# Final layer normalisation moved from GpSimd to VectorE, with per-layer weight staging and an eps tile

A Trainium2 kernel in raw Bass, reviewed for correctness before it was run.

## The reference

~~~python
import numpy as np
import jax
import jax.numpy as jnp
def _softmax(x, axis=-1):
    return jax.nn.softmax(x, axis=axis)
def _gelu(x):
    return jax.nn.gelu(x, approximate=True)
def _silu(x):
    return jax.nn.silu(x)
def _sigmoid(x):
    return jax.nn.sigmoid(x)
def _layernorm(x, axis=-1, eps=1e-05):
    m = jnp.mean(x, axis=axis, keepdims=True)
    v = jnp.var(x, axis=axis, keepdims=True)
    return (x - m) / jnp.sqrt(v + eps)
def _scatter_add(tgt, idx, src, axis=0):
    return tgt.at[idx].add(src)
def _segment_sum(src, seg, n):
    return jax.ops.segment_sum(src, seg, n)
kernel_name = 'mk_adj_resnorm_d1_adj_r2_e16536'
def setup_inputs(seed: int=0):
    np.random.seed(seed)
    _w = jnp.asarray
    def _rec_inputs():
        import jax
        import jax.numpy as jnp
        _gk = jax.random.key(seed)
        x = -0.0002928 + 1 * jax.random.normal(jax.random.fold_in(_gk, 1), (2048, 256), jnp.float32)
        _a = jax.random.bernoulli(jax.random.fold_in(_gk, 2), 0.00390625, (2048, 2048))
        _a = jnp.logical_or(_a, jnp.swapaxes(_a, -1, -2))
        _a = jnp.logical_or(_a, jnp.eye(2048, dtype=bool))
        _af = _a.astype(jnp.float32)
        adj = _af
        return (x, adj)
    x, adj = _rec_inputs()
    def _L0_gnn_setup():
        import jax, jax.numpy as jnp
        import numpy as np
        N = 4096
        D = 256
        L = 2
        NEG_SLOPE = 0.01
        def _gat_layer(x, W, adj):
            proj = x @ W
            Wh, Ws = jnp.split(proj, 2, axis=-1)
            scores = Wh @ Ws.T
            a = jax.nn.softmax(scores, axis=-1) * adj
            out = a @ Wh
            out = out + x
            return jax.nn.leaky_relu(out, NEG_SLOPE)
        key = jax.random.key(seed)
        k1, k2, k3 = jax.random.split(key, 3)
        inputs = jax.random.normal(k1, (N, D), dtype=jnp.float32)
        adj = jax.random.randint(k2, (N, N), 0, 2).astype(jnp.float32)
        W_stack = jax.random.normal(k3, (L, D, 2 * D), dtype=jnp.float32) * (1.0 / np.sqrt(D))
        return {'inputs': inputs, 'adj': adj, 'W_stack': W_stack}
    _L0_gnn_all = _L0_gnn_setup()
    _L0_gnn_in = {k: v for k, v in _L0_gnn_all.items() if k in ('W_stack',)}
    del _L0_gnn_all
    return {'x': x, 'adj': adj, 'L0_gnn_W_stack': _L0_gnn_in['W_stack']}
def reference(x, adj, L0_gnn_W_stack):
    import jax
    import jax.numpy as jnp
    def _L0_gnn_ref(inputs, adj, W_stack):
        import jax, jax.numpy as jnp
        import numpy as np
        N = 4096
        D = 256
        L = 2
        NEG_SLOPE = 0.01
        def _gat_layer(x, W, adj):
            proj = x @ W
            Wh, Ws = jnp.split(proj, 2, axis=-1)
            scores = Wh @ Ws.T
            a = jax.nn.softmax(scores, axis=-1) * adj
            out = a @ Wh
            out = out + x
            return jax.nn.leaky_relu(out, NEG_SLOPE)
        x = inputs
        for l in range(W_stack.shape[0]):
            x = _gat_layer(x, W_stack[l], adj)
        return x
    x = _layernorm(x + _L0_gnn_ref(x, adj, L0_gnn_W_stack), axis=-1)
    return x
_drawn_inputs = setup_inputs
def setup_inputs(seed=0):
    import zlib
    import numpy as np
    out = dict(_drawn_inputs(seed))
    spreads = {}
    factors = {}
    for name, (base, spread) in spreads.items():
        noise = np.random.default_rng([zlib.crc32(name.encode()), seed]).standard_normal(out[name].shape)
        drawn = base * np.exp(spread * noise) if base else spread * noise
        out[name] = jnp.asarray(drawn.astype(out[name].dtype))
    for name, factor in factors.items():
        out[name] = (out[name] * factor).astype(out[name].dtype)
    return out
~~~

## The kernel before

This version passed the check below.

~~~python
from contextlib import ExitStack
import concourse.bass as bass
from concourse import mybir
F32 = mybir.dt.float32
F32R = mybir.dt.float32r
ALU = mybir.AluOpType
ACT = mybir.ActivationFunctionType
AX_X = mybir.AxisListType.X
P = 128
BANK = 512
NEG_SLOPE = 0.01
EPS = 1e-05
def gat_resnorm_kernel(nc: bass.Bass, x: bass.AP, adj: bass.AP, W: bass.AP, out: bass.AP):
    N, D = x.shape
    L = W.shape[0]
    T = N // P
    K = D // P
    C = N // BANK
    Q = C
    JB = BANK // P
    TP_BANKS = 3
    BANK_OF_GROUP = [q % TP_BANKS for q in range(Q)]
    assert K == 2 and C == 4 and T % 2 == 0 and T >= 8 and 2 * D == BANK
    x_dram = x.rearrange("(t p) d -> t p d", p=P)
    adj_dram = adj.rearrange("(t p) n -> t p n", p=P)
    out_dram = out.rearrange("(t p) d -> t p d", p=P)
    w_dram = W.rearrange("l (k p) c -> l p k c", p=P)
    with ExitStack() as ctx:
        def sb(name, shape, dt=F32):
            return ctx.enter_context(nc.sbuf_tensor(name, shape, dt))
        def sem(name):
            return ctx.enter_context(nc.semaphore(name))
        scores = ctx.enter_context(nc.psum_tensor("scores", [P, C, BANK], F32))
        tp = ctx.enter_context(nc.psum_tensor("tp", [P, TP_BANKS, BANK], F32))
        pv = ctx.enter_context(nc.psum_tensor("pv", [P, BANK], F32))
        ident = sb("ident", [P, P])
        w_raw = sb("w_raw", [P, K, 2 * D])
        w_hi = sb("w_hi", [P, L, K, 2 * D], F32R)
        w_lo = sb("w_lo", [P, L, K, 2 * D], F32R)
        x_all = sb("x_all", [P, L, T, D])
        x_stage = sb("x_stage", [P, 2, D])
        xT_hi = sb("xT_hi", [P, 2, K, P], F32R)
        xT_lo = sb("xT_lo", [P, 2, K, P], F32R)
        proj = sb("proj", [P, 2, 2 * D])
        wh = sb("wh", [P, T, 2 * D], F32R)
        whT = sb("whT", [P, T, K, P])
        whT_hi = sb("whT_hi", [P, 2, K, P], F32R)
        whT_lo = sb("whT_lo", [P, 2, K, P], F32R)
        wsT_hi = sb("wsT_hi", [P, K, N], F32R)
        wsT_lo = sb("wsT_lo", [P, K, N], F32R)
        adj_sb = sb("adj_sb", [P, 2, N])
        probs = sb("probs", [P, 2, N])
        probsT_hi = sb("probsT_hi", [P, Q, BANK], F32R)
        probsT_lo = sb("probsT_lo", [P, Q, BANK], F32R)
        bank_max = sb("bank_max", [P, 2, C])
        neg_max = sb("neg_max", [P, 2])
        row_sum = sb("row_sum", [P, 2])
        inv_sum = sb("inv_sum", [P, 2])
        pv_lo = sb("pv_lo", [P, 2, D])
        pv_res = sb("pv_res", [P, 2, D])
        pv_sum = sb("pv_sum", [P, 2, D])
        x_last = sb("x_last", [P, 2, D])
        resid = sb("resid", [P, 2, D])
        stats = sb("stats", [P, 2, nc.vector.BN_STATS_DIM])
        mean_var = sb("mean_var", [P, 2, 2])
        var_eps = sb("var_eps", [P, 2])
        inv_std = sb("inv_std", [P, 2])
        minus_half = sb("minus_half", [P, 1])
        normed = sb("normed", [P, 2, D])
        w_loaded = sem("w_loaded")
        x_loaded = [sem("x_loaded0"), sem("x_loaded1")]
        adj_loaded = [sem("adj_loaded0"), sem("adj_loaded1")]
        out_stored = [sem("out_stored0"), sem("out_stored1")]
        consts_ready = sem("consts_ready")
        w_hi_ready = sem("w_hi_ready")
        w_split = sem("w_split")
        x_staged = sem("x_staged")
        xT_ready = sem("xT_ready")
        xT_hi_ready = sem("xT_hi_ready")
        xT_split = sem("xT_split")
        proj_ready = sem("proj_ready")
        proj_copied = sem("proj_copied")
        wh_hi_ready = sem("wh_hi_ready")
        wh_split = sem("wh_split")
        wT_ready = sem("wT_ready")
        wsT_hi_ready = sem("wsT_hi_ready")
        wT_split = sem("wT_split")
        whT_hi_ready = sem("whT_hi_ready")
        whT_split = sem("whT_split")
        scores_ready = sem("scores_ready")
        bank_max_ready = sem("bank_max_ready")
        neg_max_ready = sem("neg_max_ready")
        probs_ready = sem("probs_ready")
        inv_sum_ready = sem("inv_sum_ready")
        masked = sem("masked")
        probsT_ready = sem("probsT_ready")
        probsT_hi_ready = sem("probsT_hi_ready")
        probsT_split = sem("probsT_split")
        pv_ready = sem("pv_ready")
        pv_lo_ready = sem("pv_lo_ready")
        pv_res_ready = sem("pv_res_ready")
        pv_sum_ready = sem("pv_sum_ready")
        x_next_ready = sem("x_next_ready")
        resid_ready = sem("resid_ready")
        stats_ready = sem("stats_ready")
        mean_var_ready = sem("mean_var_ready")
        var_eps_ready = sem("var_eps_ready")
        inv_std_ready = sem("inv_std_ready")
        normed_ready = sem("normed_ready")
        block = ctx.enter_context(nc.Block())
        @block.sync
        def _(sp):
            def load_x(t, b):
                sp.dma_start(x_all[:, 0, t, :], x_dram[t]).then_inc(x_loaded[b], 16)
            def load_adj(t, b):
                sp.dma_start(adj_sb[:, b, :], adj_dram[t]).then_inc(adj_loaded[b], 16)
            def store_out(t, b):
                sp.wait_ge(normed_ready, t + 1)
                sp.dma_start(out_dram[t], normed[:, b, :]).then_inc(out_stored[b], 16)
            load_x(0, 0)
            load_x(1, 1)
            with sp.Fori(1, T // 2) as u:
                for b in range(2):
                    sp.wait_ge(x_staged, 2 * u + b - 1)
                    load_x(2 * u + b, b)
            load_adj(0, 0)
            load_adj(1, 1)
            with sp.Fori(1, T // 2) as u:
                for b in range(2):
                    sp.wait_ge(masked, C * (2 * u + b - 1))
                    load_adj(2 * u + b, b)
            for b in range(2):
                sp.wait_ge(masked, C * (T + b - 1))
                load_adj(b, b)
            for b in range(2):
                sp.wait_ge(masked, C * (T + b + 1))
                load_adj(2 + b, b)
            with sp.Fori(2, T // 2) as u:
                for b in range(2):
                    sp.wait_ge(masked, C * (T + 2 * u + b - 1))
                    load_adj(2 * u + b, b)
                    store_out(2 * u + b - 4, b)
            for t in range(T - 4, T):
                store_out(t, t % 2)
            for b in range(2):
                sp.wait_ge(out_stored[b], 16 * (T // 2))
        @block.gpsimd
        def _(pool):
            nc.gpsimd.memset(ident[:], 0.0).then_inc(consts_ready, 1)
            pool.wait_ge(consts_ready, 1)
            nc.gpsimd.affine_select(out=ident[:], in_=ident[:], compare_op=ALU.not_equal, fill=1.0,
                                    base=0, pattern=[[-1, P]], channel_multiplier=1).then_inc(consts_ready, 1)
            nc.gpsimd.memset(minus_half[:], -0.5).then_inc(consts_ready, 1)
            def stage_x(l, t, b, reuse):
                g = l * T + t
                if l == 0:
                    pool.wait_ge(x_loaded[b], 16 * ((t - b) // 2 + 1) if isinstance(t, int) else 8 * (t - b) + 16)
                else:
                    pool.wait_ge(x_next_ready, t + 1)
                if reuse:
                    pool.wait_ge(xT_ready, g - 1)
                nc.gpsimd.tensor_copy(x_stage[:, b, :], x_all[:, l, t, :]).then_inc(x_staged, 1)
            def add_x(l, t, b):
                g = l * T + t
                pool.wait_ge(pv_lo_ready, g + 1)
                nc.gpsimd.tensor_tensor(pv_res[:, b, :], pv_lo[:, b, :], x_all[:, l, t, :],
                                        ALU.add).then_inc(pv_res_ready, 1)
            def add_resid(t, b, reuse):
                pool.wait_ge(x_next_ready, T * (L - 1) + t + 1)
                if reuse:
                    pool.wait_ge(normed_ready, t - 1)
                nc.gpsimd.tensor_tensor(resid[:, b, :], x_last[:, b, :], x_all[:, 0, t, :],
                                        ALU.add).then_inc(resid_ready, 1)
            def normalise(t, b, reuse):
                pool.wait_ge(mean_var_ready, t + 1)
                nc.gpsimd.tensor_scalar(var_eps[:, b:b + 1], mean_var[:, b, 1:2], EPS, None,
                                        ALU.add).then_inc(var_eps_ready, 1)
                pool.wait_ge(var_eps_ready, t + 1)
                nc.gpsimd.tensor_tensor(inv_std[:, b:b + 1], var_eps[:, b:b + 1], minus_half[:],
                                        ALU.pow).then_inc(inv_std_ready, 1)
                pool.wait_ge(inv_std_ready, t + 1)
                if reuse:
                    pool.wait_ge(out_stored[b], 8 * (t - b))
                nc.gpsimd.tensor_scalar(normed[:, b, :], resid[:, b, :], mean_var[:, b, 0:1],
                                        inv_std[:, b:b + 1], ALU.subtract, ALU.mult).then_inc(normed_ready, 1)
            for l in range(L):
                last = l == L - 1
                stage_x(l, 0, 0, l > 0)
                stage_x(l, 1, 1, l > 0)
                with pool.Fori(1, T // 2) as u:
                    for b in range(2):
                        stage_x(l, 2 * u + b, b, True)
                if not last:
                    with pool.Fori(0, T // 2) as u:
                        for b in range(2):
                            add_x(l, 2 * u + b, b)
                else:
                    add_x(l, 0, 0)
                    add_resid(0, 0, False)
                    add_x(l, 1, 1)
                    add_resid(1, 1, False)
                    normalise(0, 0, False)
                    add_x(l, 2, 0)
                    add_resid(2, 0, True)
                    normalise(1, 1, False)
                    add_x(l, 3, 1)
                    add_resid(3, 1, True)
                    normalise(2, 0, True)
                    with pool.Fori(2, T // 2) as u:
                        for b in range(2):
                            add_x(l, 2 * u + b, b)
                            add_resid(2 * u + b, b, True)
                            normalise(2 * u + b - 1, 1 - b, True)
                    normalise(T - 1, 1, True)
        @block.scalar
        def _(act):
            for l in range(L):
                if l > 0:
                    act.wait_ge(w_split, l)
                act.dma_start(w_raw[:], w_dram[l]).then_inc(w_loaded, 16)
                if l == 0:
                    continue
            def proj_evac(l, t, b, reuse, tail):
                g = l * T + t
                act.wait_ge(proj_ready, g + 1)
                if reuse:
                    act.wait_ge(wT_ready, g - 1)
                    act.wait_ge(wh_split, g - 1)
                nc.scalar.copy(proj[:, b, :], scores[:, b, :]).then_inc(proj_copied, 1)
            def xT_evac(l, t, b, reuse):
                g = l * T + t
                act.wait_ge(xT_ready, g + 1)
                if reuse:
                    act.wait_ge(proj_ready, g - 1)
                nc.scalar.copy(xT_hi[:, b, :, :], tp[:, b, 0:D].rearrange("p (k i) -> p k i", k=K)
                               ).then_inc(xT_hi_ready, 1)
            def wT_evac(l, t, b):
                g = l * T + t
                act.wait_ge(wT_ready, g + 1)
                nc.scalar.copy(wsT_hi[:, :, bass.ts(t, P)],
                               scores[:, 2 + b, D:2 * D].rearrange("p (k i) -> p k i", k=K)
                               ).then_inc(wsT_hi_ready, 1)
            def scale_pv_lo(l, t, b):
                g = l * T + t
                act.wait_ge(pv_ready, g + 1)
                act.wait_ge(inv_sum_ready, g + 1)
                nc.scalar.activation(pv_lo[:, b, :], pv[:, D:2 * D], ACT.Copy,
                                     scale=inv_sum[:, b:b + 1]).then_inc(pv_lo_ready, 1)
            def probsT_round(l, t, q):
                act.wait_ge(probsT_ready, Q * (l * T + t) + q + 1)
                nc.scalar.copy(probsT_hi[:, q, :], tp[:, BANK_OF_GROUP[q], :]).then_inc(probsT_hi_ready, 1)
            def exponentials(l, t, b):
                g = l * T + t
                act.wait_ge(neg_max_ready, g + 1)
                nc.scalar.activation(probs[:, b, :], scores[:, :, :].rearrange("p c n -> p (c n)"), ACT.Exp,
                                     bias=neg_max[:, b:b + 1], accum_out=row_sum[:, b:b + 1]
                                     ).then_inc(probs_ready, 1)
            for l in range(L):
                again = l > 0
                xT_evac(l, 0, 0, again)
                xT_evac(l, 1, 1, again)
                proj_evac(l, 0, 0, again, False)
                xT_evac(l, 2, 0, True)
                proj_evac(l, 1, 1, again, False)
                wT_evac(l, 0, 0)
                with act.Fori(1, T // 2 - 1) as u:
                    for b in range(2):
                        xT_evac(l, 2 * u + b + 1, 1 - b, True)
                        proj_evac(l, 2 * u + b, b, True, False)
                        wT_evac(l, 2 * u + b - 1, 1 - b)
                xT_evac(l, T - 1, 1, True)
                proj_evac(l, T - 2, 0, True, False)
                wT_evac(l, T - 3, 1)
                proj_evac(l, T - 1, 1, True, False)
                wT_evac(l, T - 2, 0)
                wT_evac(l, T - 1, 1)
                exponentials(l, 0, 0)
                for q in range(Q):
                    probsT_round(l, 0, q)
                exponentials(l, 1, 1)
                with act.Fori(1, T // 2) as u:
                    for b in range(2):
                        s = 2 * u + b
                        scale_pv_lo(l, s - 2, b)
                        for q in range(Q):
                            probsT_round(l, s - 1, q)
                        exponentials(l, s, b)
                scale_pv_lo(l, T - 2, 0)
                for q in range(Q):
                    probsT_round(l, T - 1, q)
                scale_pv_lo(l, T - 1, 1)
        @block.vector
        def _(dve):
            def split_w(l):
                dve.wait_ge(w_loaded, 16 * (l + 1))
                nc.vector.tensor_copy(w_hi[:, l, :, :], w_raw[:]).then_inc(w_hi_ready, 1)
                dve.wait_ge(w_hi_ready, l + 1)
                nc.vector.tensor_tensor(w_lo[:, l, :, :], w_raw[:], w_hi[:, l, :, :].bitcast(F32),
                                        ALU.subtract).then_inc(w_split, 1)
            def xT_rest(l, t, b):
                g = l * T + t
                dve.wait_ge(xT_hi_ready, g + 1)
                nc.vector.tensor_tensor(xT_lo[:, b, :, :], tp[:, b, 0:D].rearrange("p (k i) -> p k i", k=K),
                                        xT_hi[:, b, :, :].bitcast(F32), ALU.subtract).then_inc(xT_split, 1)
            def split_wh(l, t, b):
                g = l * T + t
                dve.wait_ge(proj_copied, g + 1)
                nc.vector.tensor_copy(wh[:, t, 0:D], proj[:, b, 0:D]).then_inc(wh_hi_ready, 1)
                dve.wait_ge(wh_hi_ready, g + 1)
                nc.vector.tensor_tensor(wh[:, t, D:2 * D], proj[:, b, 0:D], wh[:, t, 0:D].bitcast(F32),
                                        ALU.subtract).then_inc(wh_split, 1)
            def wT_rest(l, t, b):
                g = l * T + t
                dve.wait_ge(wsT_hi_ready, g + 1)
                halves = scores[:, 2 + b, :].rearrange("p (h k i) -> p h k i", h=2, k=K)
                nc.vector.tensor_copy(whT[:, t, :, :], halves[:, 0])
                nc.vector.tensor_tensor(wsT_lo[:, :, bass.ts(t, P)], halves[:, 1],
                                        wsT_hi[:, :, bass.ts(t, P)].bitcast(F32),
                                        ALU.subtract).then_inc(wT_split, 1)
            def split_whT(l, t, b, reuse):
                g = l * T + t
                if reuse:
                    dve.wait_ge(scores_ready, C * (g - 1))
                nc.vector.tensor_copy(whT_hi[:, b, :, :], whT[:, t, :, :]).then_inc(whT_hi_ready, 1)
                dve.wait_ge(whT_hi_ready, g + 1)
                nc.vector.tensor_tensor(whT_lo[:, b, :, :], whT[:, t, :, :], whT_hi[:, b, :, :].bitcast(F32),
                                        ALU.subtract).then_inc(whT_split, 1)
            def maximum(l, t, b, c):
                dve.wait_ge(scores_ready, C * (l * T + t) + c + 1)
                nc.vector.tensor_reduce(bank_max[:, b, c:c + 1], scores[:, c, :], AX_X,
                                        ALU.max).then_inc(bank_max_ready, 1)
            def negate_max(l, t, b):
                dve.wait_ge(bank_max_ready, C * (l * T + t + 1))
                nc.vector.tensor_reduce(neg_max[:, b:b + 1], bank_max[:, b, :], AX_X, ALU.max,
                                        negate=True).then_inc(neg_max_ready, 1)
            def mask(l, t, b):
                g = l * T + t
                dve.wait_ge(probs_ready, g + 1)
                dve.wait_ge(adj_loaded[b], 8 * (g - b) + 16)
                for c in range(C):
                    cols = slice(c * BANK, (c + 1) * BANK)
                    nc.vector.tensor_tensor(probs[:, b, cols], probs[:, b, cols], adj_sb[:, b, cols],
                                            ALU.mult).then_inc(masked, 1)
                nc.vector.reciprocal(inv_sum[:, b:b + 1], row_sum[:, b:b + 1]).then_inc(inv_sum_ready, 1)
            def probsT_rest(l, t, q):
                dve.wait_ge(probsT_hi_ready, Q * (l * T + t) + q + 1)
                nc.vector.tensor_tensor(probsT_lo[:, q, :], tp[:, BANK_OF_GROUP[q], :],
                                        probsT_hi[:, q, :].bitcast(F32), ALU.subtract
                                        ).then_inc(probsT_split, 1)
            def epilogue(l, t, b, reuse):
                g = l * T + t
                dve.wait_ge(pv_res_ready, g + 1)
                nc.vector.scalar_tensor_tensor(out=pv_sum[:, b, :], in0=pv[:, 0:D], scalar=inv_sum[:, b:b + 1],
                                               in1=pv_res[:, b, :], op0=ALU.mult, op1=ALU.add
                                               ).then_inc(pv_sum_ready, 1)
                dve.wait_ge(pv_sum_ready, g + 1)
                if l < L - 1:
                    dst = x_all[:, l + 1, t, :]
                else:
                    dst = x_last[:, b, :]
                    if reuse:
                        dve.wait_ge(resid_ready, t - 1)
                nc.vector.scalar_tensor_tensor(out=dst, in0=pv_sum[:, b, :], scalar=NEG_SLOPE,
                                               in1=pv_sum[:, b, :], op0=ALU.mult, op1=ALU.max
                                               ).then_inc(x_next_ready, 1)
            def statistics(t, b):
                dve.wait_ge(resid_ready, t + 1)
                nc.vector.bn_stats(stats[:, b, :], resid[:, b, :]).then_inc(stats_ready, 1)
                dve.wait_ge(stats_ready, t + 1)
                nc.vector.bn_aggr(mean_var[:, b, :], stats[:, b, :]).then_inc(mean_var_ready, 1)
            def step(l, s, b, scoring=True, finish=True, norm=True, split=True, reuse=True):
                mask(l, s - 1, 1 - b)
                if finish:
                    epilogue(l, s - 2, b, reuse)
                if split:
                    split_whT(l, s + 1, 1 - b, True)
                if scoring:
                    for c in range(C - 1):
                        maximum(l, s, b, c)
                probsT_rest(l, s - 1, 0)
                probsT_rest(l, s - 1, 1)
                if scoring:
                    maximum(l, s, b, C - 1)
                    negate_max(l, s, b)
                if norm and l == L - 1:
                    statistics(s - 2, b)
                for q in range(2, Q):
                    probsT_rest(l, s - 1, q)
            split_w(0)
            for l in range(L):
                xT_rest(l, 0, 0)
                if l == 0:
                    for later in range(1, L):
                        split_w(later)
                xT_rest(l, 1, 1)
                split_wh(l, 0, 0)
                xT_rest(l, 2, 0)
                split_wh(l, 1, 1)
                wT_rest(l, 0, 0)
                with dve.Fori(1, T // 2 - 1) as u:
                    for b in range(2):
                        xT_rest(l, 2 * u + b + 1, 1 - b)
                        split_wh(l, 2 * u + b, b)
                        wT_rest(l, 2 * u + b - 1, 1 - b)
                xT_rest(l, T - 1, 1)
                split_wh(l, T - 2, 0)
                wT_rest(l, T - 3, 1)
                split_whT(l, 0, 0, l > 0)
                split_whT(l, 1, 1, l > 0)
                split_wh(l, T - 1, 1)
                wT_rest(l, T - 2, 0)
                wT_rest(l, T - 1, 1)
                for c in range(C):
                    maximum(l, 0, 0, c)
                negate_max(l, 0, 0)
                step(l, 1, 1, finish=False, norm=False)
                step(l, 2, 0, reuse=False)
                step(l, 3, 1, reuse=False)
                with dve.Fori(2, T // 2 - 1) as u:
                    for b in range(2):
                        step(l, 2 * u + b, b)
                step(l, T - 2, 0)
                step(l, T - 1, 1, split=False)
                step(l, T, 0, scoring=False, split=False)
                epilogue(l, T - 1, 1, True)
                if l == L - 1:
                    statistics(T - 1, 1)
        @block.tensor
        def _(pe):
            def transpose_x(l, t, b, reuse):
                g = l * T + t
                pe.wait_ge(x_staged, g + 1)
                if reuse:
                    pe.wait_ge(xT_split, g - 1)
                for k in range(K):
                    mm = nc.tensor.transpose(tp[:, b, k * P:(k + 1) * P], x_stage[:, b, k * P:(k + 1) * P],
                                             ident[:])
                mm.then_inc(xT_ready, 1)
            def project(l, t, b, reuse):
                g = l * T + t
                pe.wait_ge(xT_split, g + 1)
                if reuse:
                    pe.wait_ge(proj_copied, g - 1)
                for k in range(K):
                    nc.tensor.matmul(scores[:, b, :], xT_hi[:, b, k, :], w_hi[:, l, k, :],
                                     start=(k == 0), stop=False)
                    nc.tensor.matmul(scores[:, b, :], xT_hi[:, b, k, :], w_lo[:, l, k, :],
                                     start=False, stop=False)
                    mm = nc.tensor.matmul(scores[:, b, :], xT_lo[:, b, k, :], w_hi[:, l, k, :],
                                          start=False, stop=(k == K - 1))
                mm.then_inc(proj_ready, 1)
            def transpose_w(l, t, b, reuse):
                g = l * T + t
                pe.wait_ge(proj_copied, g + 1)
                if reuse:
                    pe.wait_ge(wT_split, g - 1)
                for h in range(2 * K):
                    mm = nc.tensor.transpose(scores[:, 2 + b, h * P:(h + 1) * P],
                                             proj[:, b, h * P:(h + 1) * P], ident[:])
                mm.then_inc(wT_ready, 1)
            def score(l, t, b, c):
                for k in range(K):
                    cols = slice(c * BANK, (c + 1) * BANK)
                    nc.tensor.matmul(scores[:, c, :], whT_hi[:, b, k, :], wsT_hi[:, k, cols],
                                     start=(k == 0), stop=False)
                    nc.tensor.matmul(scores[:, c, :], whT_hi[:, b, k, :], wsT_lo[:, k, cols],
                                     start=False, stop=False)
                    mm = nc.tensor.matmul(scores[:, c, :], whT_lo[:, b, k, :], wsT_hi[:, k, cols],
                                          start=False, stop=(k == K - 1))
                mm.then_inc(scores_ready, 1)
            def transpose_probs(l, t, b, q):
                g = l * T + t
                pe.wait_ge(masked, C * g + q + 1)
                bank = BANK_OF_GROUP[q]
                if q >= TP_BANKS:
                    pe.wait_ge(probsT_split, Q * g + q - TP_BANKS + 1)
                elif not (isinstance(t, int) and g == 0):
                    held = max(r for r in range(Q) if BANK_OF_GROUP[r] == bank)
                    pe.wait_ge(probsT_split, Q * (g - 1) + held + 1)
                for j in range(JB):
                    lhs = probs[:, b, (q * JB + j) * P:(q * JB + j + 1) * P]
                    mm = nc.tensor.transpose(tp[:, bank, j * P:(j + 1) * P], lhs, ident[:])
                mm.then_inc(probsT_ready, 1)
            def weigh(l, t, q):
                g = l * T + t
                pe.wait_ge(probsT_split, Q * g + q + 1)
                if q == 0 and not (isinstance(t, int) and g == 0):
                    pe.wait_ge(pv_sum_ready, g)
                for j in range(JB):
                    first, final = q == 0 and j == 0, q == Q - 1 and j == JB - 1
                    rows = q * JB + j
                    hi, lo = (a[:, q, j * P:(j + 1) * P] for a in (probsT_hi, probsT_lo))
                    def with_lo():
                        nc.tensor.matmul(pv[:, 0:D], lo, wh[:, rows, 0:D], start=False, stop=False)
                    if final:
                        with_lo()
                    mm = nc.tensor.matmul(pv[:, :], hi, wh[:, rows, :], start=first, stop=final)
                    if not final:
                        with_lo()
                if q == Q - 1:
                    mm.then_inc(pv_ready, 1)
            def step(l, s, b):
                g = l * T + s
                pe.wait_ge(whT_split, g + 1)
                pe.wait_ge(probs_ready, g)
                for c in range(C - 1):
                    score(l, s, b, c)
                transpose_probs(l, s - 1, 1 - b, 0)
                transpose_probs(l, s - 1, 1 - b, 1)
                score(l, s, b, C - 1)
                value_rest(l, s - 1, 1 - b)
            def value_rest(l, t, b):
                transpose_probs(l, t, b, 2)
                weigh(l, t, 0)
                transpose_probs(l, t, b, 3)
                for q in range(1, Q):
                    weigh(l, t, q)
            pe.wait_ge(consts_ready, 2)
            for l in range(L):
                again = l > 0
                transpose_x(l, 0, 0, again)
                transpose_x(l, 1, 1, again)
                pe.wait_ge(w_split, l + 1)
                project(l, 0, 0, again)
                transpose_x(l, 2, 0, True)
                project(l, 1, 1, again)
                transpose_w(l, 0, 0, again)
                with pe.Fori(1, T // 2 - 1) as u:
                    for b in range(2):
                        transpose_x(l, 2 * u + b + 1, 1 - b, True)
                        project(l, 2 * u + b, b, True)
                        transpose_w(l, 2 * u + b - 1, 1 - b, True)
                transpose_x(l, T - 1, 1, True)
                project(l, T - 2, 0, True)
                transpose_w(l, T - 3, 1, True)
                project(l, T - 1, 1, True)
                transpose_w(l, T - 2, 0, True)
                transpose_w(l, T - 1, 1, True)
                pe.wait_ge(whT_split, l * T + 1)
                pe.wait_ge(wh_split, (l + 1) * T)
                pe.wait_ge(wT_split, (l + 1) * T)
                for c in range(C):
                    score(l, 0, 0, c)
                step(l, 1, 1)
                with pe.Fori(1, T // 2) as u:
                    for b in range(2):
                        step(l, 2 * u + b, b)
                transpose_probs(l, T - 1, 1, 0)
                transpose_probs(l, T - 1, 1, 1)
                value_rest(l, T - 1, 1)
_INS = ['x', 'adj', 'L0_gnn_W_stack']
_OUTS = [((2048, 256), 'float32')]
def kernel(**inputs):
    import numpy as _np
    import concourse.bacc as _bacc
    from concourse import mybir as _mybir
    from concourse.bass_utils import run_bass_kernel_spmd as _run
    nc = _bacc.Bacc("TRN2", target_bir_lowering=False, num_devices=1)
    arrays, args = {}, []
    for name in _INS:
        a = _np.ascontiguousarray(inputs[name])
        arrays[f"in_{name}_dram"] = a
        args.append(nc.dram_tensor(f"in_{name}_dram", a.shape, _mybir.dt.from_np(a.dtype), kind="ExternalInput").ap())
    for i, (shape, dtype) in enumerate(_OUTS):
        dt = _mybir.dt.from_np(_np.dtype(dtype))
        args.append(nc.dram_tensor(f"out_{i}_dram", shape, dt, kind="ExternalOutput").ap())
    gat_resnorm_kernel(nc, *args)
    r = _run(nc, [arrays], core_ids=[0])
    got = tuple(r.results[0][f"out_{i}_dram"] for i in range(len(_OUTS)))
    return got[0]
~~~

## The change

The change takes the wide normalising pass of the last layer off GpSimd and runs it on VectorE, one step behind the epilogue, so that GpSimd keeps the residual adds and the `[P, 1]` inverse standard deviation. `bn_stats` and `bn_aggr` are separated, with a `probsT_rest` between them in `step`. Each layer's weights get their own part of `w_raw` and their own load semaphore, so ScalarE issues both loads at the start without waiting for a split. The epsilon becomes a constant tile added by `tensor_tensor`.

~~~diff
--- before.py
+++ after.py
@@ -33,9 +33,9 @@
         scores = ctx.enter_context(nc.psum_tensor("scores", [P, C, BANK], F32))
         tp = ctx.enter_context(nc.psum_tensor("tp", [P, TP_BANKS, BANK], F32))
         pv = ctx.enter_context(nc.psum_tensor("pv", [P, BANK], F32))
         ident = sb("ident", [P, P])
-        w_raw = sb("w_raw", [P, K, 2 * D])
+        w_raw = sb("w_raw", [P, L, K, 2 * D])
         w_hi = sb("w_hi", [P, L, K, 2 * D], F32R)
         w_lo = sb("w_lo", [P, L, K, 2 * D], F32R)
         x_all = sb("x_all", [P, L, T, D])
         x_stage = sb("x_stage", [P, 2, D])
@@ -65,10 +65,11 @@
         mean_var = sb("mean_var", [P, 2, 2])
         var_eps = sb("var_eps", [P, 2])
         inv_std = sb("inv_std", [P, 2])
         minus_half = sb("minus_half", [P, 1])
+        eps = sb("eps", [P, 1])
         normed = sb("normed", [P, 2, D])
-        w_loaded = sem("w_loaded")
+        w_loaded = [sem(f"w_loaded{l}") for l in range(L)]
         x_loaded = [sem("x_loaded0"), sem("x_loaded1")]
         adj_loaded = [sem("adj_loaded0"), sem("adj_loaded1")]
         out_stored = [sem("out_stored0"), sem("out_stored1")]
         consts_ready = sem("consts_ready")
@@ -150,8 +151,10 @@
             pool.wait_ge(consts_ready, 1)
             nc.gpsimd.affine_select(out=ident[:], in_=ident[:], compare_op=ALU.not_equal, fill=1.0,
                                     base=0, pattern=[[-1, P]], channel_multiplier=1).then_inc(consts_ready, 1)
             nc.gpsimd.memset(minus_half[:], -0.5).then_inc(consts_ready, 1)
+            nc.gpsimd.memset(eps[:], EPS).then_inc(consts_ready, 1)
+            pool.wait_ge(consts_ready, 4)
             def stage_x(l, t, b, reuse):
                 g = l * T + t
                 if l == 0:
                     pool.wait_ge(x_loaded[b], 16 * ((t - b) // 2 + 1) if isinstance(t, int) else 8 * (t - b) + 16)
@@ -170,20 +173,15 @@
                 if reuse:
                     pool.wait_ge(normed_ready, t - 1)
                 nc.gpsimd.tensor_tensor(resid[:, b, :], x_last[:, b, :], x_all[:, 0, t, :],
                                         ALU.add).then_inc(resid_ready, 1)
-            def normalise(t, b, reuse):
+            def inverse_std(t, b):
                 pool.wait_ge(mean_var_ready, t + 1)
-                nc.gpsimd.tensor_scalar(var_eps[:, b:b + 1], mean_var[:, b, 1:2], EPS, None,
+                nc.gpsimd.tensor_tensor(var_eps[:, b:b + 1], mean_var[:, b, 1:2], eps[:],
                                         ALU.add).then_inc(var_eps_ready, 1)
                 pool.wait_ge(var_eps_ready, t + 1)
                 nc.gpsimd.tensor_tensor(inv_std[:, b:b + 1], var_eps[:, b:b + 1], minus_half[:],
                                         ALU.pow).then_inc(inv_std_ready, 1)
-                pool.wait_ge(inv_std_ready, t + 1)
-                if reuse:
-                    pool.wait_ge(out_stored[b], 8 * (t - b))
-                nc.gpsimd.tensor_scalar(normed[:, b, :], resid[:, b, :], mean_var[:, b, 0:1],
-                                        inv_std[:, b:b + 1], ALU.subtract, ALU.mult).then_inc(normed_ready, 1)
             for l in range(L):
                 last = l == L - 1
                 stage_x(l, 0, 0, l > 0)
                 stage_x(l, 1, 1, l > 0)
@@ -194,34 +192,24 @@
                     with pool.Fori(0, T // 2) as u:
                         for b in range(2):
                             add_x(l, 2 * u + b, b)
                 else:
-                    add_x(l, 0, 0)
-                    add_resid(0, 0, False)
-                    add_x(l, 1, 1)
-                    add_resid(1, 1, False)
-                    normalise(0, 0, False)
-                    add_x(l, 2, 0)
-                    add_resid(2, 0, True)
-                    normalise(1, 1, False)
-                    add_x(l, 3, 1)
-                    add_resid(3, 1, True)
-                    normalise(2, 0, True)
+                    for t in range(4):
+                        add_x(l, t, t % 2)
+                        add_resid(t, t % 2, t >= 2)
+                        if t:
+                            inverse_std(t - 1, 1 - t % 2)
                     with pool.Fori(2, T // 2) as u:
                         for b in range(2):
                             add_x(l, 2 * u + b, b)
                             add_resid(2 * u + b, b, True)
-                            normalise(2 * u + b - 1, 1 - b, True)
-                    normalise(T - 1, 1, True)
+                            inverse_std(2 * u + b - 1, 1 - b)
+                    inverse_std(T - 1, 1)
         @block.scalar
         def _(act):
             for l in range(L):
-                if l > 0:
-                    act.wait_ge(w_split, l)
-                act.dma_start(w_raw[:], w_dram[l]).then_inc(w_loaded, 16)
-                if l == 0:
-                    continue
-            def proj_evac(l, t, b, reuse, tail):
+                act.dma_start(w_raw[:, l, :, :], w_dram[l]).then_inc(w_loaded[l], 16)
+            def proj_evac(l, t, b, reuse):
                 g = l * T + t
                 act.wait_ge(proj_ready, g + 1)
                 if reuse:
                     act.wait_ge(wT_ready, g - 1)
@@ -258,21 +246,21 @@
             for l in range(L):
                 again = l > 0
                 xT_evac(l, 0, 0, again)
                 xT_evac(l, 1, 1, again)
-                proj_evac(l, 0, 0, again, False)
+                proj_evac(l, 0, 0, again)
                 xT_evac(l, 2, 0, True)
-                proj_evac(l, 1, 1, again, False)
+                proj_evac(l, 1, 1, again)
                 wT_evac(l, 0, 0)
                 with act.Fori(1, T // 2 - 1) as u:
                     for b in range(2):
                         xT_evac(l, 2 * u + b + 1, 1 - b, True)
-                        proj_evac(l, 2 * u + b, b, True, False)
+                        proj_evac(l, 2 * u + b, b, True)
                         wT_evac(l, 2 * u + b - 1, 1 - b)
                 xT_evac(l, T - 1, 1, True)
-                proj_evac(l, T - 2, 0, True, False)
+                proj_evac(l, T - 2, 0, True)
                 wT_evac(l, T - 3, 1)
-                proj_evac(l, T - 1, 1, True, False)
+                proj_evac(l, T - 1, 1, True)
                 wT_evac(l, T - 2, 0)
                 wT_evac(l, T - 1, 1)
                 exponentials(l, 0, 0)
                 for q in range(Q):
@@ -291,12 +279,12 @@
                 scale_pv_lo(l, T - 1, 1)
         @block.vector
         def _(dve):
             def split_w(l):
-                dve.wait_ge(w_loaded, 16 * (l + 1))
-                nc.vector.tensor_copy(w_hi[:, l, :, :], w_raw[:]).then_inc(w_hi_ready, 1)
+                dve.wait_ge(w_loaded[l], 16)
+                nc.vector.tensor_copy(w_hi[:, l, :, :], w_raw[:, l, :, :]).then_inc(w_hi_ready, 1)
                 dve.wait_ge(w_hi_ready, l + 1)
-                nc.vector.tensor_tensor(w_lo[:, l, :, :], w_raw[:], w_hi[:, l, :, :].bitcast(F32),
+                nc.vector.tensor_tensor(w_lo[:, l, :, :], w_raw[:, l, :, :], w_hi[:, l, :, :].bitcast(F32),
                                         ALU.subtract).then_inc(w_split, 1)
             def xT_rest(l, t, b):
                 g = l * T + t
                 dve.wait_ge(xT_hi_ready, g + 1)
@@ -365,14 +353,23 @@
                                                ).then_inc(x_next_ready, 1)
             def statistics(t, b):
                 dve.wait_ge(resid_ready, t + 1)
                 nc.vector.bn_stats(stats[:, b, :], resid[:, b, :]).then_inc(stats_ready, 1)
-                dve.wait_ge(stats_ready, t + 1)
+            def aggregate(b):
                 nc.vector.bn_aggr(mean_var[:, b, :], stats[:, b, :]).then_inc(mean_var_ready, 1)
-            def step(l, s, b, scoring=True, finish=True, norm=True, split=True, reuse=True):
+            def normalise(t, b, reuse):
+                if reuse:
+                    dve.wait_ge(out_stored[b], 8 * (t - b))
+                dve.wait_ge(inv_std_ready, t + 1)
+                nc.vector.tensor_scalar(normed[:, b, :], resid[:, b, :], mean_var[:, b, 0:1],
+                                        inv_std[:, b:b + 1], ALU.subtract, ALU.mult).then_inc(normed_ready, 1)
+            def step(l, s, b, scoring=True, finish=True, split=True):
+                first = isinstance(s, int)
                 mask(l, s - 1, 1 - b)
+                if l == L - 1 and not (first and s < 3):
+                    normalise(s - 3, 1 - b, not (first and s < 5))
                 if finish:
-                    epilogue(l, s - 2, b, reuse)
+                    epilogue(l, s - 2, b, not (first and s < 4))
                 if split:
                     split_whT(l, s + 1, 1 - b, True)
                 if scoring:
                     for c in range(C - 1):
@@ -381,12 +378,16 @@
                 probsT_rest(l, s - 1, 1)
                 if scoring:
                     maximum(l, s, b, C - 1)
                     negate_max(l, s, b)
-                if norm and l == L - 1:
+                if l == L - 1 and finish:
                     statistics(s - 2, b)
-                for q in range(2, Q):
-                    probsT_rest(l, s - 1, q)
+                    dve.wait_ge(stats_ready, s - 1)
+                    probsT_rest(l, s - 1, 2)
+                    aggregate(b)
+                else:
+                    probsT_rest(l, s - 1, 2)
+                probsT_rest(l, s - 1, 3)
             split_w(0)
             for l in range(L):
                 xT_rest(l, 0, 0)
                 if l == 0:
@@ -412,20 +413,25 @@
                 wT_rest(l, T - 1, 1)
                 for c in range(C):
                     maximum(l, 0, 0, c)
                 negate_max(l, 0, 0)
-                step(l, 1, 1, finish=False, norm=False)
-                step(l, 2, 0, reuse=False)
-                step(l, 3, 1, reuse=False)
-                with dve.Fori(2, T // 2 - 1) as u:
+                step(l, 1, 1, finish=False)
+                for t in range(2, 6):
+                    step(l, t, t % 2)
+                with dve.Fori(3, T // 2 - 1) as u:
                     for b in range(2):
                         step(l, 2 * u + b, b)
                 step(l, T - 2, 0)
                 step(l, T - 1, 1, split=False)
                 step(l, T, 0, scoring=False, split=False)
+                if l == L - 1:
+                    normalise(T - 2, 0, True)
                 epilogue(l, T - 1, 1, True)
                 if l == L - 1:
                     statistics(T - 1, 1)
+                    dve.wait_ge(stats_ready, T)
+                    aggregate(1)
+                    normalise(T - 1, 1, True)
         @block.tensor
         def _(pe):
             def transpose_x(l, t, b, reuse):
                 g = l * T + t
~~~

## The check

The check is the build for the chip, then a run in the instruction-level simulator with its race detector on. The run must end, and the outputs must be finite and agree with the reference within bounds. The ways it can end:

A. it passes
B. a data race: two accesses to the same memory (SBUF, PSUM or DRAM) that nothing orders, a PSUM bank conflict among them
C. a semaphore race: a wait that different increments can meet, or an increment or clear that is not ordered with a wait and can change what the wait sees
D. deadlock or hang: instructions wait on each other for ever, whether the build finds the cycle, the simulator stops, or the run times out
E. NaN or inf turns up in an output or on the way
F. wrong values: finite, but they differ from the reference by more than the check allows
G. a read of memory that was never written or still holds another tile's data, or an access out of bounds
H. the build refuses the kernel: no space, an operand or instruction that the hardware rules do not allow, or a check of the builder such as low-precision accumulation
I. the chip stops the program with an error

## The review, before the run

**SBUF space.** Every `sb(...)` stays open in the `ExitStack`, so the sizes add up. Bytes per partition after the change:
- `ident` 512; `w_raw`, `w_hi`, `w_lo` 3 × 8192.
- `x_all` 32768; `x_stage` 2048; `xT_hi/lo` 4096; `proj` 4096.
- `wh` 32768; `whT` 16384; `whT_hi/lo` 4096; `wsT_hi/lo` 32768.
- `adj_sb` 16384; `probs` 16384; `probsT_hi/lo` 16384.
- Six `[P, 2, D]` tiles, 12288.

The total is 215552, plus about 150 for the small tiles. The Trainium skill's SBUF page gives 224 KiB active and about 208 KiB usable after the 16 KiB descriptor scratch, which is 212992 bytes. The old version needed about 211600 and fitted with some 1.4 KB spare. `w_raw = sb("w_raw", [P, L, K, 2 * D])` adds 4096, and the new total passes the limit by about 2.7 KB. If the scratch is reserved although no DMA is issued from GpSimd here, allocation fails at build.

**Cross-engine order, VectorE against GpSimd, last layer.** In step `s`, VectorE runs `normalise(s - 3, ...)` before `epilogue(l, s - 2, ...)`. `normalise` waits `dve.wait_ge(inv_std_ready, t + 1)`.

GpSimd runs `add_x(t)`, `add_resid(t)`, then `inverse_std(t - 1, ...)`. At step 3:
- VectorE waits for `inv_std_ready >= 1`, which `inverse_std(0)` supplies.
- GpSimd reaches `inverse_std(0)` only after `add_resid(1)`, which waits `x_next_ready >= 16 + 2`.
- `x_next_ready` stands at 17: sixteen from layer 0 and one from `epilogue(0)` in step 2. The eighteenth comes from `epilogue(1)`, behind the blocked `normalise(0)`.

This is a closed cycle, and it would recur at every later step and in the tail (`normalise(T - 2)` before `epilogue(T - 1)`). The old code had no VectorE wait on `inv_std_ready`. A kernel that builds therefore hangs in layer 1.

**Weights.** `w_loaded[l]` has one DMA and one wait at 16, and each layer has its own slice of `w_raw`. Safe.

**Constants.** `consts_ready` gets four increments. GpSimd waits for 4 before reading `eps` or `minus_half`. TensorE's wait for 2 is met by `affine_select`, since the memsets follow it on the same queue. Safe.

**stats and mean_var.** `dve.wait_ge(stats_ready, s - 1)` matches tile `s - 2`. `aggregate` overwrites `mean_var[b]` for tile `s - 2` after `normalise(s - 4)` in the previous step, and that waited for `inv_std` and so for GpSimd's read. Safe.

**resid, normed and stores.** `add_resid(t)` waits `normed_ready >= t - 1`, which covers the last reader of that `resid` slot. `out_stored[b] >= 8 * (t - b)` equals 16 per earlier store in the slot. SP's `store_out(2u + b - 4)` follows a mask already done in the previous step, so these waits add no further cycle.

**inv_std and var_eps.** The slot is rewritten two tiles later, behind `mean_var_ready`, which VectorE raises after its read in `normalise`. Safe.

**PSUM.** The `scores`, `tp` and `pv` traffic keeps its old waits. `probsT_rest` for groups 2 and 3 keeps its order, with `aggregate` between them, and `aggregate` does not touch PSUM.

**Numerics.** The operations and dtypes are the same, and adding `eps` from a tile equals the old immediate. No new uninitialised read was found.

**Least trusted.** Two places: the doubled `w_raw` against the SBUF budget, and `normalise` ahead of `epilogue` in `step`. The allocation comes first, because no instruction runs if it is refused. What stays open is whether the allocator really holds the scratch back. If it does not, the cycle decides.

Chances: A 0.01, B 0.005, C 0.005, D 0.40, E 0.003, F 0.005, G 0.007, H 0.56, I 0.005.

Forecast: H

## The result

The version was refused by the build.

~~~text
AssertionError: ran out of SBUF while allocating tensor resid (dt.float32[128, 2, 256]); need 2048B, have 1248B (base=228096, top=229344)
  line 573, in kernel: gat_resnorm_kernel(nc, *args)
  line 63, in gat_resnorm_kernel: resid = sb("resid", [P, 2, D])
  line 30, in sb: return ctx.enter_context(nc.sbuf_tensor(name, shape, dt))
~~~

## The repair

A later version passed the same check. Against the failing version:

~~~diff
--- before.py
+++ after.py
@@ -35,8 +35,8 @@
         pv = ctx.enter_context(nc.psum_tensor("pv", [P, BANK], F32))
         ident = sb("ident", [P, P])
         w_raw = sb("w_raw", [P, L, K, 2 * D])
-        w_hi = sb("w_hi", [P, L, K, 2 * D], F32R)
-        w_lo = sb("w_lo", [P, L, K, 2 * D], F32R)
+        w_hi = sb("w_hi", [P, K, 2 * D], F32R)
+        w_lo = sb("w_lo", [P, K, 2 * D], F32R)
         x_all = sb("x_all", [P, L, T, D])
         x_stage = sb("x_stage", [P, 2, D])
         xT_hi = sb("xT_hi", [P, 2, K, P], F32R)
@@ -195,14 +195,14 @@
                 else:
                     for t in range(4):
                         add_x(l, t, t % 2)
-                        add_resid(t, t % 2, t >= 2)
                         if t:
                             inverse_std(t - 1, 1 - t % 2)
+                        add_resid(t, t % 2, t >= 2)
                     with pool.Fori(2, T // 2) as u:
                         for b in range(2):
                             add_x(l, 2 * u + b, b)
+                            inverse_std(2 * u + b - 1, 1 - b)
                             add_resid(2 * u + b, b, True)
-                            inverse_std(2 * u + b - 1, 1 - b)
                     inverse_std(T - 1, 1)
         @block.scalar
         def _(act):
@@ -281,9 +281,11 @@
         def _(dve):
             def split_w(l):
                 dve.wait_ge(w_loaded[l], 16)
-                nc.vector.tensor_copy(w_hi[:, l, :, :], w_raw[:, l, :, :]).then_inc(w_hi_ready, 1)
+                if l > 0:
+                    dve.wait_ge(proj_ready, l * T)
+                nc.vector.tensor_copy(w_hi[:], w_raw[:, l, :, :]).then_inc(w_hi_ready, 1)
                 dve.wait_ge(w_hi_ready, l + 1)
-                nc.vector.tensor_tensor(w_lo[:, l, :, :], w_raw[:, l, :, :], w_hi[:, l, :, :].bitcast(F32),
+                nc.vector.tensor_tensor(w_lo[:], w_raw[:, l, :, :], w_hi[:].bitcast(F32),
                                         ALU.subtract).then_inc(w_split, 1)
             def xT_rest(l, t, b):
                 g = l * T + t
@@ -390,9 +392,6 @@
             split_w(0)
             for l in range(L):
                 xT_rest(l, 0, 0)
-                if l == 0:
-                    for later in range(1, L):
-                        split_w(later)
                 xT_rest(l, 1, 1)
                 split_wh(l, 0, 0)
                 xT_rest(l, 2, 0)
@@ -411,6 +410,8 @@
                 split_wh(l, T - 1, 1)
                 wT_rest(l, T - 2, 0)
                 wT_rest(l, T - 1, 1)
+                if l < L - 1:
+                    split_w(l + 1)
                 for c in range(C):
                     maximum(l, 0, 0, c)
                 negate_max(l, 0, 0)
@@ -448,11 +449,11 @@
                 if reuse:
                     pe.wait_ge(proj_copied, g - 1)
                 for k in range(K):
-                    nc.tensor.matmul(scores[:, b, :], xT_hi[:, b, k, :], w_hi[:, l, k, :],
+                    nc.tensor.matmul(scores[:, b, :], xT_hi[:, b, k, :], w_hi[:, k, :],
                                      start=(k == 0), stop=False)
-                    nc.tensor.matmul(scores[:, b, :], xT_hi[:, b, k, :], w_lo[:, l, k, :],
+                    nc.tensor.matmul(scores[:, b, :], xT_hi[:, b, k, :], w_lo[:, k, :],
                                      start=False, stop=False)
-                    mm = nc.tensor.matmul(scores[:, b, :], xT_lo[:, b, k, :], w_hi[:, l, k, :],
+                    mm = nc.tensor.matmul(scores[:, b, :], xT_lo[:, b, k, :], w_hi[:, k, :],
                                           start=False, stop=(k == K - 1))
                 mm.then_inc(proj_ready, 1)
             def transpose_w(l, t, b, reuse):
~~~

## Which parts matter

Each of these was run through the same check:

- only the part of the repair at lines 38 to 39 (from `w_hi = sb("w_hi", [P, L, K, 2 * D], F32R)`) of the failing version: was refused by the build ("IndexError: too many indices for AP: access pattern is 3-dimensional, but 4 were indexed /   line 573, in kernel: gat_resnorm_kernel(nc, *args) /   line 280, in gat_resnorm_kernel: @block.vector")
- the repair without its part at lines 198 to 201 (from `add_resid(t, t % 2, t >= 2)`) of the failing version: deadlocked ("DeadlockException: Deadlock detected! / simulate(): machine quiescent with 22 timeline(s) still parked — deadlock: /   core 0 I-1517: parked on SemWait { wait: SyncWait { sync_type: semaphore, id: 142, ant_name: Some("inv_std_ready"), wait_mode: sem_ge_imm, wait_value: Some(1), wait_reg: None }, receive_overhead_ns: 7 }")
- the repair without its part at lines 204 to 205 (from `add_resid(2 * u + b, b, True)`) of the failing version: deadlocked ("DeadlockException: Deadlock detected! / simulate(): machine quiescent with 7 timeline(s) still parked — deadlock: /   core 0 I-1659: parked on SemWait { wait: SyncWait { sync_type: semaphore, id: 142, ant_name: Some("inv_std_ready"), wait_mode: sem_ge_reg, wait_value: None, wait_reg: Some("DVE_tmp_1656") }, receive_overhead_ns: 7 }")
- the repair without its part at lines 284 to 286 (from `nc.vector.tensor_copy(w_hi[:, l, :, :], w_raw[:, l, :, :]).then_inc(w_`) of the failing version: was refused by the build ("IndexError: too many indices for AP: access pattern is 3-dimensional, but 4 were indexed /   line 572, in kernel: gat_resnorm_kernel(nc, *args) /   line 280, in gat_resnorm_kernel: @block.vector")
- the repair without its part at lines 393 to 395 (from `if l == 0:`) of the failing version: deadlocked ("DeadlockException: Deadlock detected! / simulate(): machine quiescent with 37 timeline(s) still parked — deadlock: /   core 0 I-1947: parked on DeviceAcquire { device: Engine { engine: PE, component: WAIT_STAGE }, role: OTHER, parts: DeviceParts { mask: 65535, mode: 0 } }")
- the repair without its part at lines 414 to 455 (from `for c in range(C):`) of the failing version: was refused by the build ("IndexError: too many indices for AP: access pattern is 3-dimensional, but 4 were indexed /   line 572, in kernel: gat_resnorm_kernel(nc, *args) /   line 433, in gat_resnorm_kernel: @block.tensor")

## Why

**The refusal.** `w_raw = sb("w_raw", [P, L, K, 2 * D])` doubles `w_raw` from 4096 to 8192 bytes per partition, in a kernel with little room left.

The tensors allocated before `resid` are, in bytes per partition:
- `ident` 512; `w_raw`, `w_hi` and `w_lo` 24576; `x_all` 32768; `x_stage` 2048.
- `xT_hi` and `xT_lo` 4096; `proj` 4096; `wh` 32768; `whT` 16384; `whT_hi` and `whT_lo` 4096.
- `wsT_hi` and `wsT_lo` 32768; `adj_sb` 16384; `probs` 16384; `probsT_hi` and `probsT_lo` 16384.
- Four small tiles 56; `pv_lo`, `pv_res`, `pv_sum` and `x_last` 8192.

That is 211512. The tool's base is 228096, which is 16584 more: 16 KiB plus 200 bytes. This fits the 16 KiB descriptor scratch that the Trainium skill's SBUF page describes, plus some padding. The tool does not itemise it.

From 228096 to the top, 229344, only 1248 bytes remain, and `resid` needs 2048. Even if it had fitted, `normed` would have needed another 2048. With the old `w_raw` the base would have been 4096 lower, leaving 5344 for two 2048-byte tiles and the small ones. The new `eps` tile is 4 bytes and comes after the failing line.

**What cures it.** Dropping `L` from `w_hi` and `w_lo` frees 8192 bytes. With only that part, the build gets past every allocation and stops at `@block.vector` with an IndexError. So lines 38 and 39 remove the space fault. The index edits in `split_w` and `project` follow from the new shape, and leaving out either part gives the same kind of IndexError.

One weight buffer now serves both layers, so layer 1's split must come after layer 0's projections. This is why `split_w(l + 1)` moves behind the last `wT_rest`. With the early loop kept, the run deadlocked. VectorE waits there for `proj_ready` to reach 16, with `xT_rest(l, 1, 1)` behind it. TensorE's `project(l, 1, 1)` waits for the second `xT_split`, which that `xT_rest` would give.

**A second fault behind the first.** The two `inverse_std` moves have nothing to do with space. In the failing version's code order for layer 1:
- VectorE, step 3: `normalise(0)` waits for `inv_std_ready >= 1`; `epilogue(1)` comes after it.
- GpSimd: `add_resid(1)` waits for `x_next_ready >= 18`; `inverse_std(0)` comes after it.

`epilogue(1)` gives the eighteenth increment and `inverse_std(0)` the first `inv_std_ready`, so each engine waits on what lies behind the other's wait. Leaving out the first move deadlocked on `inv_std_ready` with `wait_value: Some(1)`.

Leaving out only the second move deadlocked on a register wait. This fits step 6, the first trip of VectorE's loop. There `normalise(3)` precedes `epilogue(4)`, while GpSimd's `add_resid(4)` precedes `inverse_std(3)`.

With `inverse_std(t - 1)` ahead of `add_resid(t)`, it needs `mean_var_ready`, which VectorE raises in the previous step. Both cures are real, and the full repair passed.

**Not settled.** The added `dve.wait_ge(proj_ready, l * T)` was never removed alone. By code the last `wT_rest` already follows the last `project`, through `wT_ready`, `proj_copied` and `proj_ready`, so it may be redundant (not run). Shrinking `w_raw` back with its old handshake was not run either.

## On a chip

The refused build never reaches a chip, but the limit is physical: the Trainium skill's SBUF page gives 224 KiB active per partition, with an unbacked address hole above, and, counted from the tool's base, `resid` would have ended at 230144, beyond 229376. The semaphore cycle behind it rests on the code and the simulator's deadlock. The same waits would leave a chip's engines stuck.

## The review in hindsight

The review was right. The deciding step was adding up every tile, since the `ExitStack` frees nothing: 215552 bytes plus small ones against about 208 KiB. Its estimate of "about 2.7 KB" over matches the tool's figures, by which `resid` and `normed` together lack 2848 bytes plus the small tiles.

It left open whether the 16 KiB scratch is held back when no DMA is issued from GpSimd. The base of 228096 is consistent with the scratch being held. The earlier version's pass could not have settled this, because that version fits either way.

It also traced the `normalise` and `epilogue` cycle to step 3 with the right counts, and ranked it second because no instruction runs if allocation fails. The run without the first `inverse_std` move confirmed that cycle, down to the wait value of 1.

## What to carry to other kernels

When a change enlarges a tensor in a kernel that keeps all its tensors open, add up the bytes per partition again and compare them with the active size less the descriptor scratch, before tracing any semaphore. A build refusal can hide a later fault, so keep tracing after finding one. When work moves from one engine to another, write both engines' orders side by side: a new wait placed ahead of an instruction that the other engine needs closes a cycle if what it waits for lies behind the other engine's wait for that instruction. When two passes come to share one buffer, the second write must be ordered after the first pass's last read, and must stand in its own queue behind every instruction that this read depends on.
